# A change to a kernel

A Trainium2 kernel in Tile. Each change is traced through the code before it is run; then its result is given, and at the end why.

## The inputs

The reference program's inputs, by name, type and shape:

~~~text
L0_attn_hidden_states: float32 [16, 256, 256]
L0_attn_Wr: float32 [2048, 256]
L0_attn_Wk: float32 [2048, 256]
L0_attn_Wv: float32 [2048, 256]
L0_attn_Wo: float32 [256, 2048]
L0_attn_time_decay: float32 [16, 128]
L0_attn_time_first: float32 [16, 128]
L0_attn_time_mix_k: float32 [1, 1, 256]
L0_attn_time_mix_v: float32 [1, 1, 256]
L0_attn_time_mix_r: float32 [1, 1, 256]
L0_ffn_wq_gate: int32 [704, 256]
L0_ffn_s_gate: float32 [704]
L0_ffn_wq_up: int32 [704, 256]
L0_ffn_s_up: float32 [704]
L0_ffn_wq_down: int32 [256, 704]
L0_ffn_s_down: float32 [256]
L1_attn_w_qa: float32 [192, 256]
L1_attn_q_a_ln_w: float32 [192]
L1_attn_w_qb: float32 [3072, 192]
L1_attn_w_kva: float32 [128, 256]
L1_attn_kv_a_ln_w: float32 [64]
L1_attn_w_kvb: float32 [4096, 64]
L1_attn_w_o: float32 [256, 2048]
L1_ffn_router_w: float32 [32, 256]
L1_ffn_e_bias: float32 [32]
L1_ffn_W_gate: float32 [32, 256, 128]
L1_ffn_W_up: float32 [32, 256, 128]
L1_ffn_W_down: float32 [32, 128, 256]
L1_ffn_shared_gate: float32 [256, 256]
L1_ffn_shared_up: float32 [256, 256]
L1_ffn_shared_down: float32 [256, 256]
~~~

## The kernel

This version passes the check below. Parts that the changes do not touch are left out, as marked.

~~~python
from contextlib import ExitStack
import numpy as np
import concourse.bass as bass
import concourse.tile as tile
from concourse import mybir
from concourse._compat import with_exitstack
F32 = mybir.dt.float32
I32 = mybir.dt.int32
U32 = mybir.dt.uint32
AF = mybir.ActivationFunctionType
ALU = mybir.AluOpType
AX = mybir.AxisListType
PSUM = bass.MemoryType.PSUM
DRAM = bass.MemoryType.DRAM
P = 128
D = 256
DC = D // P
S = 256
BLK = 512
NTT = BLK // P
NH = 16
# ... lines 22 to 24 left out
QLR, KVLR, DN, DR, DV = 192, 64, 128, 64, 128
DQ = DN + DR
QR = QLR - P
E, I, K, NG, TKG, NSH = 32, 128, 4, 8, 3, 2
EPG = E // NG
ROUTE_SCALE = 2.5
LN_EPS, RMS_EPS = 1e-5, 1e-6
MASKED = -1e30
TAKEN = -3e38
FAR = 65536.0
CONST_COLS = {
    "ident": P,
    "mask": 3 * P,
    "before": P,
    "q_cos": BLK,
    "q_sin": BLK,
    "k_cos": NTT * DR,
    "k_sin": NTT * DR,
# ... lines 43 to 52 stand in the diff
    c["ident"] = np.eye(P)
    later = np.where(p[None, :] > p[:, None], MASKED, 0.0)
    c["mask"] = np.concatenate([later, np.zeros((P, P)), later], 1)
    c["before"] = p[:, None] < p[None, :]
    half = DR // 2
    f = np.float32
    inv_freq = f(1.0) / f(10000.0) ** (np.arange(0, DR, 2, dtype=f) / f(DR))
    freqs = np.outer(np.arange(S, dtype=f), inv_freq)
    cos, sin = np.cos(freqs), np.sin(freqs)
    q_cos, q_sin = np.ones((P, S)), np.zeros((P, S))
    q_cos[KVLR : KVLR + half] = q_cos[KVLR + half :] = cos.T
    q_sin[KVLR : KVLR + half] = sin.T
    q_sin[KVLR + half :] = -sin.T
    c["q_cos"], c["q_sin"] = np.tile(q_cos, 2), np.tile(q_sin, 2)
    k_cos = np.concatenate([cos, cos], 1).reshape(S // P, P, DR)
    k_sin = np.concatenate([-sin, sin], 1).reshape(S // P, P, DR)
    for name, a in (("k_cos", k_cos), ("k_sin", k_sin)):
        c[name] = np.tile(a, (NTT * P // S, 1, 1)).transpose(1, 0, 2).reshape(P, -1)
# ... lines 71 to 77 stand in the diff
    nc = tc.nc
    T = out.shape[0]
    NB = T // BLK
    NT = T // P
    half = cap // 2
    slots = E * cap
    keep = ctx.enter_context(tc.tile_pool(name="keep", bufs=1))
    dram = ctx.enter_context(tc.tile_pool(name="dram", bufs=1, space=DRAM))
    small = ctx.enter_context(tc.tile_pool(name="small", bufs=4))
    n_const = sum(CONST_COLS.values())
    const = keep.tile([P, n_const], F32, name="const")
    cst, at = {}, 0
    for name, n in CONST_COLS.items():
        cst[name] = const[:, at : at + n]
        at += n
    ident = cst["ident"]
    nhalf = keep.tile([P, 8], F32, name="nhalf")
    nc.gpsimd.memset(nhalf, -0.5)
    ones = keep.tile([P, P], F32, name="ones")
    nc.gpsimd.memset(ones, 1.0)
    zeros = keep.tile([P, D], F32, name="zeros")
    nc.gpsimd.memset(zeros, 0.0)
    xs = [keep.tile([P, NTT, XW], F32, name=f"xs{b}") for b in range(NB)]
# ... lines 101 to 108 stand in the diff
        t = small.tile([P, n], F32, tag=f"rs{n}", name="rs_t")
        nc.vector.tensor_scalar(t, src, mult, eps, ALU.mult, ALU.add)
        last_of["pow"] = nc.gpsimd.tensor_tensor(dst, t, nhalf[:, :n], ALU.pow).ins
    def moments(ys):
        n = len(ys)
        mv = small.tile([P, n, 2], F32, tag=f"mv{n}", name="mv")
        for i, y in enumerate(ys):
            st = small.tile([P, 6], F32, tag="bn", name="bn")
            nc.vector.bn_stats(st, y)
            nc.vector.bn_aggr(mv[:, i, :], st)
        rstd = small.tile([P, n], F32, tag=f"rstd{n}", name="rstd")
        rsqrt(rstd, mv[:, :, 1], 1.0, LN_EPS)
        return mv, rstd
    def normalize(ys, dsts, mv, rstd, eng=nc.vector):
        if eng is nc.scalar:
            shift = small.tile([P, len(ys)], F32, tag=f"shift{len(ys)}", name="shift")
            nc.vector.scalar_tensor_tensor(shift, mv[:, :, 0], -1.0, rstd, ALU.mult, ALU.mult)
        for i, (y, dst) in enumerate(zip(ys, dsts)):
            if eng is nc.scalar:
                nc.scalar.activation(
                    dst, y, AF.Identity, bias=shift[:, i : i + 1], scale=rstd[:, i : i + 1]
                )
            else:
                nc.vector.tensor_scalar(
                    dst, y, mv[:, i, 0:1], rstd[:, i : i + 1], ALU.subtract, ALU.mult
# ... lines 134 to 136 left out
    def transposed(b, pool, psum, tag, name="xT"):
        xT = pool.tile([P, DC, BLK], F32, tag=name, name="xT")
        for c in range(DC):
            ps = psum.tile([P, BLK], F32, tag=tag, name="xT_ps")
            for tt in range(NTT):
                nc.tensor.transpose(
                    ps[:, tt * P : (tt + 1) * P], x_t[b * NTT + tt][:, c * P : (c + 1) * P], ident
                )
            nc.scalar.copy(xT[:, c, :], ps)
        return xT
    def added(b, o_ps):
        x = x_t[b * NTT : (b + 1) * NTT]
        for tt in range(NTT):
            nc.vector.tensor_tensor(x[tt], o_ps[tt], x[tt], ALU.add)
# ... lines 151 to 156 left out
    def glu(xT, wg, wu, chunks, pool, psum, tag):
        hT = pool.tile([P, len(chunks), BLK], F32, tag="hT", name="hT")
        for i, (f, n) in enumerate(chunks):
# ... lines 160 to 170 left out
            sg = pool.tile([P, BLK], F32, tag="sg", name="sg", bufs=2)
# ... lines 172 to 176 left out
        for i, (_, n) in enumerate(chunks):
# ... lines 178 to 184 left out
    def dequantized(pool, name, w):
# ... lines 186 to 188 left out
        rows = [(c, min(P, wq.shape[0] - c)) for c in range(0, wq.shape[0], P)]
        for i, (c, n) in enumerate(rows):
            q = pool.tile([P, HID], I32, tag="wq", name="wq", bufs=2)[:n, :n_out]
            nc.scalar.dma_start(out=q, in_=wq[c : c + n, :])
            nc.vector.scalar_tensor_tensor(
                w[:n, i, :], q, -ZERO_POINT, sc[:n, :], ALU.add, ALU.mult
            )
    with ExitStack() as ph:
        wp = ph.enter_context(tc.tile_pool(name="w0", bufs=1))
        pio = ph.enter_context(tc.tile_pool(name="io0", bufs=2))
        pm = ph.enter_context(tc.tile_pool(name="mix0", bufs=2))
        phd = ph.enter_context(tc.tile_pool(name="head0", bufs=2))
        ps_p = ph.enter_context(tc.tile_pool(name="ps_p", bufs=4, space=PSUM))
        ps_o = ph.enter_context(tc.tile_pool(name="ps_o", bufs=1, space=PSUM))
        mixes = wp.tile([P, 3 * DC], F32, name="mixes")
# ... lines 204 to 210 left out
        nc.scalar.activation(decay, decay, AF.Exp, scale=-1.0)
        rest = wp.tile([P, 3 * DC], F32, name="rest")
        nc.vector.tensor_scalar(rest, mixes, -1.0, 1.0, ALU.mult, ALU.add)
        def load_xT(b):
            xb = pio.tile([P, DC, 2, S + 1], F32, tag="xb", name="xb")
            nc.gpsimd.memset(xb[:, :, :, 0:1], 0.0)
            for c in range(DC):
                nc.sync.dma_start(
                    out=xb[:, c, :, 1:],
                    in_=a["xT"][c * P : (c + 1) * P, b * BLK : (b + 1) * BLK].rearrange(
                        "p (s t) -> p s t", s=2
                    ),
                )
            return xb
        def load_x(b):
# ... lines 226 to 233 stand in the diff
        for n in ("Wk", "Wr", "Wv"):
            w3[n] = wp.tile([P, DC, NH * P], F32, name=f"w_{n}")
        w_o = wp.tile([P, NH, D], F32, name="w_o")
        for h in range(0, NH, 2):
            for n in ("Wk", "Wr", "Wv"):
                nc.sync.dma_start(
                    out=w3[n][:, :, h * P : (h + 2) * P],
                    in_=a[n][:, h * P : (h + 2) * P].rearrange("(c p) o -> p c o", p=P),
                )
            nc.sync.dma_start(
                out=w_o[:, h : h + 2, :],
# ... lines 245 to 247 left out
        def mixed(xb):
            got = []
            for j in range(3):
                xm = pm.tile([P, DC, BLK], F32, tag=f"xm{j}", name="xm")
                for c in range(DC):
                    at = j * DC + c
                    t = pm.tile([P, 2, S], F32, tag="mt", name="mt")
                    nc.scalar.activation(
                        t, xb[:, c, :, 1:], AF.Copy, scale=mixes[:, at : at + 1]
                    )
                    nc.vector.scalar_tensor_tensor(
                        xm[:, c, :].rearrange("p (s t) -> p s t", s=2),
                        xb[:, c, :, :S],
                        rest[:, at : at + 1],
                        t,
                        ALU.mult,
                        ALU.add,
                    )
                got.append(xm)
            return got
        def project(name, xm, h):
            ps = ps_p.tile([P, BLK], F32, tag="proj", name="proj")
            for c in range(DC):
                nc.tensor.matmul(
# ... lines 272 to 275 left out
                    stop=(c == DC - 1),
# ... lines 277 to 279 left out
        def head(xms, h):
# ... lines 281 to 290 left out
            st = phd.tile([P, 2, S], F32, tag="st", name="st")
            nc.gpsimd.memset(st[:, :, 0:1], 0.0)
            for s in range(2):
                nc.vector.tensor_tensor_scan(
                    st[:, s, 1:],
                    decay[:, h : h + 1].to_broadcast([P, S - 1]),
                    kv[:, s, : S - 1],
                    0.0,
                    ALU.mult,
                    ALU.add,
                )
            su = phd.tile([P, BLK], F32, tag="su", name="su")
            nc.vector.scalar_tensor_tensor(
# ... lines 304 to 306 left out
                st.rearrange("p s t -> p (s t)"),
                ALU.mult,
                ALU.add,
            )
            wkv = phd.tile([P, BLK], F32, tag="wkv", name="wkv", bufs=3)
            nc.gpsimd.tensor_tensor(wkv, su, r_sb, ALU.mult)
            return wkv
        def out_project(os, wkv, h):
            for tt in range(NTT):
                nc.tensor.matmul(
                    os[tt],
# ... lines 318 to 323 left out
        def behind():
            b, h, wkv, os = waiting.pop(0)
            out_project(os, wkv, h)
            if h == NH - 1:
                added(b, os)
        xms = mixed(xb0)
        for b in range(NB):
            if b + 1 < NB:
                nxt = load_xT(b + 1)
            sp_last = load_x(b)
            if b == 1:
                with tc.issue_after(sp_last):
                    nc.sync.dma_start(
# ... lines 337 to 348 stand in the diff
                    xms_next = mixed(nxt)
                wkv = head(xms, h)
                while len(waiting) >= 2:
                    behind()
                if os is None:
                    os = [
# ... lines 355 to 369 stand in the diff
                        dequantized(wq, "up", w_up)
                        dequantized(wq, "down", w_down)
            if b + 1 < NB:
                xms = xms_next
        while waiting:
            behind()
    w1 = ctx.enter_context(tc.tile_pool(name="w1", bufs=1, reuse_waits="tile"))
    w_router = w1.tile([P, DC, E], F32, name="w_router")
    e_bias = w1.tile([P, E], F32, name="e_bias")
    sh_gate = w1.tile([P, DC, NSH * I], F32, name="sh_gate")
    sh_up = w1.tile([P, DC, NSH * I], F32, name="sh_up")
    sh_down = w1.tile([P, NSH, D], F32, name="sh_down")
    mo = ctx.enter_context(tc.tile_pool(name="moe", bufs=1, reuse_waits="tile"))
    mo_x = ctx.enter_context(tc.tile_pool(name="x3", bufs=3, reuse_waits="tile"))
    mo_h = ctx.enter_context(tc.tile_pool(name="h3", bufs=3, reuse_waits="tile"))
    att = ExitStack()
    w2 = att.enter_context(tc.tile_pool(name="w2", bufs=1, reuse_waits="tile"))
    w_lat = w2.tile([P, DC, QLR + KVLR + DR], F32, name="w_lat")
    w_q = w2.tile([P, NH, P], F32, name="w_q")
    w_qr = w2.tile([P, NH // 2, P], F32, name="w_qr")
    w_ov = w2.tile([P, NH // 2, D], F32, name="w_ov")
    q_ln = w2.tile([P, 2], F32, name="q_ln")
    kv_ln = w2.tile([P, KVLR], F32, name="kv_ln")
    def load_expert(e):
        w = we.tile([P, 3 * D], F32, tag="w", name="w_e")
        nc.sync.dma_start(out=w, in_=a["W_experts"][e])
        return w
    pl = att.enter_context(tc.tile_pool(name="lat", bufs=2, reuse_waits="tile"))
    k_cos = cst["k_cos"].rearrange("p (t d) -> p t d", t=NTT)
    k_sin = cst["k_sin"].rearrange("p (t d) -> p t d", t=NTT)
    HR = DR // 2
# ... lines 401 to 403 left out
    def latents(b, psum, tag):
        xT = transposed(b, mo_x, psum, tag)
        yield
# ... lines 407 to 409 left out
        for tt in range(NTT):
            ps = psum.tile([P, BLK], F32, tag=tag, name="lat_ps")[:, : QLR + KVLR + DR]
            for c in range(DC):
# ... lines 413 to 421 left out
            for k, (lo, n) in enumerate(((0, QLR), (QLR, KVLR))):
                nc.scalar.activation(
# ... lines 424 to 426 left out
                    accum_out=ss[:, k, tt : tt + 1],
# ... lines 428 to 434 left out
        for tt in range(NTT):
            scale = rms[:, 0, tt : tt + 1]
            nc.scalar.activation(cq[:, tt, :P], lat[:, tt, :P], AF.Copy, scale=scale)
            nc.scalar.activation(
# ... lines 439 to 441 left out
                scale=scale,
# ... lines 443 to 469 left out
        ps = psum.tile([P, BLK], F32, tag=tag, name="kT_ps")
# ... lines 471 to 475 left out
    with ExitStack() as ph:
        wt = ph.enter_context(tc.tile_pool(name="wt", bufs=1, reuse_waits="tile"))
# ... lines 478 to 502 left out
        for h in (0, NH // 2):
            rows = slice(h * P, (h + NH // 2) * P)
# ... lines 505 to 509 left out
        with ExitStack() as ff:
            ph_ = ff.enter_context(tc.tile_pool(name="h1", bufs=2, reuse_waits="tile"))
            ps_t = ff.enter_context(tc.tile_pool(name="ps_t", bufs=2, space=PSUM))
            ps_g = ff.enter_context(tc.tile_pool(name="ps_g", bufs=4, space=PSUM))
            ps_d = ff.enter_context(tc.tile_pool(name="ps_d", bufs=2, space=PSUM))
            def finish_ffn(b, hT):
                os = []
# ... lines 517 to 522 left out
            def products(part):
                wqb, wo1 = halves[part]
                pairs = range(part * NH // 4, (part + 1) * NH // 4)
                for pair in pairs:
# ... lines 527 to 540 left out
                    nc.vector.tensor_copy(w_q[:, 2 * pair : 2 * pair + 2, :KVLR], ps)
                    nc.vector.tensor_copy(w_qr[:, pair, :KVLR], ps_r)
                for pair in pairs:
                    ps = ps_t.tile([P, BLK], F32, tag="t", name="wo_ps")[:, :D]
                    for k in range(2):
                        h = 2 * pair + k
                        nc.tensor.matmul(
                            ps[k * KVLR : (k + 1) * KVLR, :],
                            lhsT=wkvb[:, h, 1, :],
                            rhs=wo1[:, h - part * NH // 2, :],
# ... lines 551 to 553 left out
                    nc.scalar.copy(w_ov[:, pair, :], ps)
            last = None
            xT = transposed(0, mo_x, ps_t, "t")
            for b in range(NB):
                hT = glu(xT, w_gate, w_up, HID_CH, ph_, ps_g, "g")
                if b + 1 < NB:
                    xT = transposed(b + 1, mo_x, ps_t, "t")
                if last is not None:
                    finish_ffn(*last)
                last = (b, hT)
                if b in (NB - 6, NB - 5):
                    products(b - NB + 6)
                if b == NB - 4:
                    first_latents = latents(0, ps_t, "t")
                if b >= NB - 4:
                    for _ in range(3):
                        next(first_latents, None)
            finish_ffn(*last)
        ffw.close()
    GT = NTT
    carry = mo.tile([P, E], F32, name="carry")
    nc.gpsimd.memset(carry, 0.0)
    riota = cst["riota"]
    N8 = GT * NG
    def tt_(out_, x, y, op):
        nc.vector.tensor_tensor(out_, x, y, op)
    def over(x, n):
        return x.unsqueeze(1).to_broadcast([P, n, E])
    def along(x):
        return x.unsqueeze(2).to_broadcast([P, GT, E])
# ... lines 584 to 590 stand in the diff
    def route(b, psum, tag):
        xT = xTs[b] = transposed(b, mo_x, psum, tag)
        yield
        l_ps = psum.tile([P, BLK], F32, tag=tag, name="l_ps")[:, : GT * E].rearrange(
            "p (t e) -> p t e", t=GT
        )
        for t in range(GT):
            for c in range(DC):
                mm = nc.tensor.matmul(
                    l_ps[:, t, :],
                    lhsT=xT[:, c, t * P : (t + 1) * P],
                    rhs=w_router[:, c, :],
                    start=(c == 0),
                    stop=(c == DC - 1),
                )
        last_of["PE"] = mm.ins
        sco = tl("sco", GT, E)
        nc.scalar.activation(sco, l_ps, AF.Exp, scale=-1.0)
        nc.vector.tensor_scalar(sco, sco, 1.0, None, ALU.add)
        nc.vector.reciprocal(sco, sco)
        yield
        sc = tl("sc", GT, E)
        tt_(sc, sco, over(e_bias, GT), ALU.add)
        v = sc.rearrange("p n (g a b) -> p (n g) a b", a=2, b=2)
        hi, lo = tl("hi", N8, 2), tl("lo", N8, 2)
        tt_(hi, v[:, :, :, 0], v[:, :, :, 1], ALU.max)
        tt_(lo, v[:, :, :, 0], v[:, :, :, 1], ALU.min)
# ... lines 618 to 620 left out
        tt_(m3, lo[:, :, 0], lo[:, :, 1], ALU.max)
        tt_(m2, m2, m3, ALU.max)
        gs = tl("gs", GT, NG)
        tt_(gs.rearrange("p n g -> p (n g)"), m1, m2, ALU.add)
        yield
        mine = gs.unsqueeze(3).to_broadcast([P, GT, NG, NG])
        other = gs.unsqueeze(2).to_broadcast([P, GT, NG, NG])
        tri = cst["tri8"].rearrange("p (i j) -> p i j", i=NG)
        gt, eq8 = tl("gt", GT, NG, NG), tl("eq8", GT, NG, NG)
        tt_(gt, other, mine, ALU.is_gt)
        tt_(eq8, other, mine, ALU.is_equal)
        tt_(eq8, eq8, tri.unsqueeze(1).to_broadcast([P, GT, NG, NG]), ALU.mult)
# ... lines 633 to 688 left out
        slot = tl("slot", K, GT)
# ... lines 690 to 692 left out
    def after(ins, earlier, why):
        tc.add_manual_dep(
            ins,
            earlier.name,
            mybir.DependencyInfo(mybir.DependencyClass.Sync, mybir.DependencyReason.DATA),
            reason=why,
        )
    def scatter(b, which):
        dest = dests[b]
        for t, k in [divmod(j, K) for j in which]:
            put = nc.gpsimd.indirect_dma_start(
                out=xp_d[:, :],
                out_offset=bass.IndirectOffsetOnAxis(ap=dest[:, k, t : t + 1], axis=0),
                in_=xs[b][:, t, :],
                in_offset=None,
                bounds_check=slots - 1,
                oob_is_err=False,
            )
            if scattered:
                tc.declare_no_dep(put.ins, group="scatter", reason="other rows")
            tc.add_to_no_dep_group("scatter", put.ins)
            scattered.append(put.ins)
    def shared_glu(b, psum, tag, hTs, f):
        hTs.append(
            glu(
                xTs[b],
                sh_gate[:, :, f * P : (f + 1) * P],
                sh_up[:, :, f * P : (f + 1) * P],
                [(0, P)],
                mo_h,
                psum,
                tag,
            )
        )
    def shared_down(b, psum, tag, hTs, pair):
        ps = psum.tile([P, BLK], F32, tag=tag, name="sh_ps").rearrange("p (k d) -> p k d", k=2)
        for k in range(2):
            tt = 2 * pair + k
            for f in range(NSH):
                mm = nc.tensor.matmul(
                    ps[:, k, :],
                    lhsT=hTs[f][:, 0, tt * P : (tt + 1) * P],
                    rhs=sh_down[:, f, :],
                    start=(f == 0),
# ... lines 737 to 750 stand in the diff
        pc = ph.enter_context(tc.tile_pool(name="ctx", bufs=2))
        ps_m = ph.enter_context(tc.tile_pool(name="ps_m", bufs=3, space=PSUM))
        ps_s = ph.enter_context(tc.tile_pool(name="ps_s", bufs=2, space=PSUM))
        ps_a = ph.enter_context(tc.tile_pool(name="ps_a", bufs=2, space=PSUM))
        ps_c = ph.enter_context(tc.tile_pool(name="ps_c", bufs=1, space=PSUM))
        NP = NH // 2
        turned = [pq.tile([P, BLK], F32, name=f"turned{i}", bufs=1) for i in range(3)]
        for t in turned:
            nc.gpsimd.memset(t[:KVLR, :], 0.0)
        def queries(cqT, pair):
            pss = []
            for k in range(2):
                ps = ps_m.tile([P, BLK], F32, tag="m", name="q_ps")
                nc.tensor.matmul(
                    ps, lhsT=w_q[:, 2 * pair + k, :], rhs=cqT[:, 0, :], start=True, stop=False
                )
                pss.append(ps)
            for k, ps in enumerate(pss):
                rows = slice(k * QR, (k + 1) * QR)
                nc.tensor.matmul(
                    ps, lhsT=w_qr[rows, pair, :], rhs=cqT[rows, 1, :], start=False, stop=True
                )
            return pss
        def turn(ps, h):
            qT = pq.tile([P, BLK], F32, tag="qT", name="qT")
            qr = turned[h % 3]
            lo, hi = slice(KVLR, KVLR + HR), slice(KVLR + HR, P)
            nc.vector.tensor_tensor(qT, ps, cst["q_cos"], ALU.mult)
            nc.vector.tensor_tensor(qr[lo, :], ps[hi, :], cst["q_sin"][hi, :], ALU.mult)
            nc.vector.tensor_tensor(qr[hi, :], ps[lo, :], cst["q_sin"][lo, :], ALU.mult)
            nc.gpsimd.tensor_tensor(qT, qT, qr, ALU.add)
            return qT
        parts = ((0, P), (P, 3 * P))
        class Softmax:
            def __init__(self):
                self.pr = pa.tile([P, 2, 3 * P], F32, tag="pr", name="pr", bufs=6)
                self.nm = pa.tile([P, 2, 2], F32, tag="nm", name="nm")
                self.rs = pa.tile([P, 2, 2], F32, tag="rs", name="rs")
                self.ps, self.sm = [None, None], [None, None]
            def scores(self, qT, kT, s):
                ps = self.ps[s] = ps_s.tile([P, 3 * P], F32, tag="s", name="s_ps")
                for i, (lo, hi) in enumerate(parts):
# ... lines 793 to 799 left out
            def maxima(self, s):
                sm = self.sm[s] = pa.tile([P, 3 * P], F32, tag="sm", name="sm")
                for i, (lo, hi) in enumerate(parts):
                    nc.vector.tensor_tensor_reduce(
# ... lines 804 to 806 left out
                        scale=-(DQ**-0.5),
# ... lines 808 to 810 left out
                        accum_out=self.nm[:, s, i : i + 1],
                    )
            def exps(self, s):
                for i, (lo, hi) in enumerate(parts):
                    nc.scalar.activation(
# ... lines 816 to 819 left out
                        scale=-1.0,
                        accum_out=self.rs[:, s, i : i + 1],
# ... lines 822 to 857 left out
        def output(b, half, s):
            cT = cTs[b, half]
            ps = ps_m.tile([P, BLK], F32, tag="m", name="o_ps").rearrange("p (k d) -> p k d", k=2)
            for k in range(2):
                at = (2 * s + k) * P
# ... lines 863 to 870 left out
            x2 = xs[b][:, 2 * s : 2 * s + 2, :D]
            nc.vector.tensor_tensor(x2, ps, x2, ALU.add)
        lats, routes, norms, sh_hTs = {}, {}, {}, {}
        def shared(b, part):
            if 0 <= b < SH_EARLY:
                if part < 2:
                    shared_glu(b, ps_m, "m", sh_hTs.setdefault(b, []), part)
                else:
                    shared_down(b, ps_m, "m", sh_hTs[b], part - 2)
        def step_latents(b):
            if b < NB:
                if b not in lats:
                    lats[b] = latents(b, ps_m, "m")
                next(lats[b])
        def step_route(b):
            if b >= 0:
                if b not in routes:
                    routes[b] = route(b, ps_m, "m")
                next(routes[b], None)
        def first_place(b, p):
            last = b - 1
            if p == 3 and last >= 0:
                x = x_t[last * NTT : (last + 1) * NTT]
                normalize(x, x, *norms.pop(last), eng=nc.scalar)
            if p == 4:
                step_latents(b + 1)
            if p >= 5:
                step_route(last)
            if p == 0:
                step_route(last - 1)
        def second_place(b, p):
            last = b - 1
            if p < 2:
                step_route(last - 1)
            if 3 <= p:
                step_route(last)
            if p == 4:
                step_latents(b + 1)
            if p <= 5 or p == 7:
                step_latents(b + 2 if p == 7 else b + 1)
            if p in (1, 2) and last >= 0:
                output(last, 1, p - 1)
                if p == 2:
                    norms[last] = moments(x_t[last * NTT : (last + 1) * NTT])
            if p in (5, 6):
                output(b, 0, p - 5)
# ... lines 917 to 926 stand in the diff
        NS = NB * NP
        engines = {nc.tensor.engine, nc.vector.engine, nc.scalar.engine, nc.gpsimd.engine}
        with tc.manual_schedule(engines=engines):
            qTs, sms = {}, {}
            step_latents(1)
            for n in range(-2, NS + 1):
                b, p = divmod(n, NP)
                todo = scatters(b - 2, p)
                def one_scatter():
                    if todo:
                        scatter(todo[0][0], [todo.pop(0)[1]])
# ... lines 938 to 940 left out
                if scored is not None:
                    kT = latent[scored // NP][2]
                    heads = sms[scored] = [Softmax(), Softmax()]
                    qT2 = qTs.pop(scored)
# ... lines 945 to 956 left out
                if seen is not None:
                    pair = sms.pop(seen)
                    kf = latent[seen // NP][1]
                    part, j = divmod(seen % NP, NP // 2)
                    if j == 0:
                        cT = cTs[seen // NP, part] = pc.tile(
                            [P, NP // 2, BLK], F32, tag="cT", name="cT"
                        )
                    c_ps = ps_c.tile([P, 2, S], F32, tag="c", name="c_ps")
                    aTs0 = keys_first(pair, 0)
                if asked is not None:
                    qTs[asked] = [turn(ps, 2 * asked + k) for k, ps in enumerate(q_ps)]
# ... lines 969 to 972 left out
                if seen is not None:
                    contexts(c_ps, *aTs0, kf, 0)
                    aTs1 = keys_first(pair, 1)
# ... lines 976 to 986 left out
                    nc.scalar.copy(cT[:, j, :], c_ps.rearrange("p s t -> p (s t)"))
                one_scatter()
            step_route(NB - 2)
            last = NB - 1
            for s in range(2):
                output(last, 1, s)
            x = x_t[last * NTT :]
            layernorm(x, x)
    att.close()
    AHEAD = 26
# ... lines 997 to 1147 stand in the diff
            nm = pg.tile([P, NTT], F32, tag="nm", name="nm")
            nc.vector.scalar_tensor_tensor(nm, mv[:, :, 0], -1.0, rstd, ALU.mult, ALU.mult)
# ... lines 1150 to 1161 stand in the diff
    v = {n: np.asarray(x) for n, x in inputs.items()}
    x = v["L0_attn_hidden_states"]
    B, T = x.shape[0], x.shape[0] * x.shape[1]
    cap = -(-(T * 5) // (4 * E))
    def columns(n, p):
        return v[n].reshape(-1, p).T
    def rows(w):
        return w.reshape(E, DC, P, I).transpose(0, 2, 1, 3).reshape(E, P, DC * I)
    c = constants()
    c["expert"] = np.tile(np.arange(E) * cap, (P, 1))
    q_ln = v["L1_attn_q_a_ln_w"].reshape(-1)
    w_qb = v["L1_attn_w_qb"].reshape(NH, DQ, QLR)
    given = {
        "const": np.concatenate([c[n].reshape(P, -1) for n in CONST_COLS], 1).astype(np.float32),
        "x": x.reshape(T, D),
        "xT": x.reshape(T, D).T,
        "Wr": v["L0_attn_Wr"].T,
        "Wk": v["L0_attn_Wk"].T,
        "Wv": v["L0_attn_Wv"].T,
        "Wo": v["L0_attn_Wo"].T,
        "time_decay": v["L0_attn_time_decay"].T,
        "time_first": v["L0_attn_time_first"].T,
        "mixes": np.concatenate([columns(f"L0_attn_time_mix_{n}", P) for n in "kvr"], 1),
        "wq_gate": v["L0_ffn_wq_gate"].T,
        "wq_up": v["L0_ffn_wq_up"].T,
        "wq_down": v["L0_ffn_wq_down"].T,
# ... lines 1188 to 1190 left out
        "w_qa": v["L1_attn_w_qa"].T,
        "w_kva": v["L1_attn_w_kva"].T,
        "q_a_ln_w": np.stack([q_ln[:P], np.tile(q_ln[P:], 2)], 1),
        "kv_a_ln_w": v["L1_attn_kv_a_ln_w"],
        "w_qb_nope": w_qb[:, :DN].reshape(NH * DN, QLR),
        "w_qb_pe": w_qb[:, DN:].reshape(NH * DR, QLR).T,
        "w_kvb": v["L1_attn_w_kvb"],
        "w_o": v["L1_attn_w_o"].T,
        "router_w": v["L1_ffn_router_w"].T,
        "e_bias": v["L1_ffn_e_bias"],
        "W_experts": np.concatenate([rows(v["L1_ffn_W_gate"]), rows(v["L1_ffn_W_up"]), v["L1_ffn_W_down"]], 2),
        "shared_gate": v["L1_ffn_shared_gate"].T,
        "shared_up": v["L1_ffn_shared_up"].T,
# ... lines 1204 to 1217 left out
~~~

## The check

Each version is built for the chip and then run in the instruction-level simulator with its race detector on. The run must end, and the outputs must be finite and agree with the reference within bounds. A version can fail by a data race, a semaphore race, a deadlock, NaN or inf, wrong values, a read of memory that it has not written, or a refusal by the build. The simulator fills memory that was never written with NaN and refuses most reads of bytes that still belong to an earlier tile. Tile gives a tile its slot at its first write; tiles of one tag take their slots in the order in which the code first writes them, while other ready work may be reordered; a deadlock over slots is found when the kernel is built. The race detector takes semaphore waits and drains, with what follows from them, as order. Queue order serves between TensorE's matmuls and transposes, except in the row-tile case below; on another engine it does not order a compute instruction's write after an earlier compute instruction's read, whatever the distance. It also counts as data races, when nothing orders them, two engines on one PSUM bank and 32-partition quadrant, reads included; two matmuls from different row tiles of one tiling mode into one bank and quadrant; and two Pool instructions in which different Q7 cores both read or both write the same 16 partitions, the cores being counted from each operand's start partition. A wait on an engine's compute instruction covers its earlier compute instructions. Most reads of SBUF or PSUM bytes last written under another tensor's name are refused, padding included.

## Change 1, to the kernel above

~~~diff
--- before.py
+++ after.py
@@ -43,10 +43,9 @@
     "tri8": NG * NG,
     "riota": E,
     "expert": E,
-    "token": 1,
+    "row": K,
 }
-NSUM = 3
-XW = D + 2 * K + 1
+XW = D + 3 * K + 1
 def constants():
     p = np.arange(P)
     c = {}
@@ -71,7 +70,7 @@
     g = np.arange(NG)
     c["tri8"] = np.tile((g[None, :] < g[:, None]).reshape(1, -1), (P, 1))
     c["riota"] = np.tile(E - np.arange(E), (P, 1))
-    c["token"] = p
+    c["row"] = p[:, None] * NTT * K + np.arange(K)
     return c
 @with_exitstack
 def seq_postln_kernel(ctx: ExitStack, tc: tile.TileContext, a: dict, out: bass.AP, cap: int):
@@ -101,8 +100,9 @@
     x_t = [xs[i // NTT][:, i % NTT, :D] for i in range(NT)]
     empty = keep.tile([half, XW], F32, name="empty")
     nc.gpsimd.memset(empty, 0.0)
+    nc.gpsimd.memset(empty[:, XW - 1 :], FAR)
     xp_d = dram.tile([slots, XW], F32, name="xp_d")
-    sums = [dram.tile([T + P, D], F32, name=f"sum{s}") for s in range(NSUM)]
+    res_d = dram.tile([K * T, D], F32, name="res_d")
     last_of = {}
     def rsqrt(dst, src, mult, eps):
         n = dst.shape[-1]
@@ -226,8 +226,13 @@
             for i in range(b * NTT, (b + 1) * NTT):
                 got = nc.sync.dma_start(out=x_t[i], in_=a["x"][i * P : (i + 1) * P, :])
                 nc.gpsimd.tensor_scalar(
-                    xs[b][:, i % NTT, XW - 1 :], cst["token"], float(i * P), None, ALU.add
-                )
+                    xs[b][:, i % NTT, D + 2 * K : D + 3 * K],
+                    cst["row"],
+                    float(b * BLK * K + i % NTT * K),
+                    None,
+                    ALU.add,
+                )
+            nc.gpsimd.memset(xs[b][:, :, XW - 1 :], 0.0)
             return got.ins
         xb0 = load_xT(0)
         w3 = {}
@@ -337,12 +342,11 @@
                         out=xp_d.rearrange("(n p) d -> p n d", p=half),
                         in_=empty.unsqueeze(1).to_broadcast([half, slots // half, XW]),
                     )
-                    for sum_ in sums[1:]:
+                    for k in range(K):
                         nc.sync.dma_start(
-                            out=sum_.rearrange("(n p) d -> p n d", p=P),
-                            in_=zeros.unsqueeze(1).to_broadcast([P, NT + 1, D]),
+                            out=res_d[k * T : (k + 1) * T, :].rearrange("(p n) d -> p n d", p=P),
+                            in_=zeros.unsqueeze(1).to_broadcast([P, NT, D]),
                         )
-                    nc.sync.dma_start(out=sums[0][T:, :], in_=zeros)
             os = None
             for h in range(NH):
                 if h == NH // 2 and b + 1 < NB:
@@ -355,15 +359,6 @@
                         ps_o.tile([P, D], F32, tag=f"o{tt}", name="o_ps") for tt in range(NTT)
                     ]
                 waiting.append((b, h, wkv, os))
-                if b == 0 and h == 6:
-                    nc.vector.tensor_scalar(
-                        empty[:, XW - 1 :],
-                        cst["token"][:half, :],
-                        1.0,
-                        float(T),
-                        ALU.mult,
-                        ALU.add,
-                    )
                 if b == 0 and h == 12:
                     with tc.tile_pool(name="wq", bufs=1) as wq, tc.issue_after(act_last[0]):
                         dequantized(wq, "gate", w_gate)
@@ -584,7 +579,8 @@
     def per_choice(x):
         return x.unsqueeze(1).to_broadcast([P, K, GT, E])
     ROUTE_PARTS = 11
-    SH_EARLY = 3
+    ROUTE_PIECES = 12
+    SH_EARLY = 2
     xTs, dests, scattered = {}, {}, []
     def tl(name, *shape):
         return mo.tile([P, *shape], F32, tag=name, name=name)
@@ -737,14 +733,8 @@
                     stop=(f == NSH - 1),
                 )
         last_of["PE"] = mm.ins
-        acc = mo_h.tile([P, 2, D], F32, tag="acc", name="acc", bufs=2)
-        last_of["DVE"] = nc.vector.tensor_tensor(
-            acc, ps, xs[b][:, 2 * pair : 2 * pair + 2, :D], ALU.add
-        ).ins
-        at = (b * NTT + 2 * pair) * P
-        nc.sync.dma_start(
-            out=sums[0][at : at + 2 * P, :].rearrange("(t p) d -> p t d", p=P), in_=acc
-        )
+        x2 = xs[b][:, 2 * pair : 2 * pair + 2, :D]
+        last_of["DVE"] = nc.vector.tensor_tensor(x2, ps, x2, ALU.add).ins
     with ExitStack() as ph:
         pq = ph.enter_context(tc.tile_pool(name="q2", bufs=6))
         pa = ph.enter_context(tc.tile_pool(name="att", bufs=4))
@@ -917,10 +907,10 @@
             if p == 7:
                 shared(last, 0)
             if p == 0:
+                shared(last - 2, 3)
                 shared(last - 1, 1)
-            if p == 4:
+            if p == 6:
                 shared(last - 1, 2)
-                shared(last - 1, 3)
         def scatters(b, p):
             lo = 3 * (p - 2)
             return [(b, j) for j in range(max(lo, 0), min(lo + 3, GT * K))] if b >= 0 else []
@@ -997,151 +987,178 @@
     exp = ExitStack()
     we = exp.enter_context(tc.tile_pool(name="we", bufs=AHEAD, reuse_waits="tile"))
     experts = [load_expert(e) for e in range(AHEAD)]
+    def shared_pieces(b, psum, tag):
+        if b != NB - 1:
+            xTs[b] = transposed(b, mo_x, psum, tag)
+            yield
+        hTs = []
+        for f in range(NSH):
+            shared_glu(b, psum, tag, hTs, f)
+            yield
+        for pair in range(2):
+            shared_down(b, psum, tag, hTs, pair)
+            yield
     with ExitStack() as ph:
         ps_t = ph.enter_context(tc.tile_pool(name="ps_t3", bufs=8, space=PSUM))
-        sh_hTs = {}
-        def behind_last(f, *args):
+        parts_ = [p for b in range(SH_EARLY, NB - 1) for p in [shared_pieces(b, ps_t, "t")] * 5]
+        routing = route(NB - 1, ps_t, "t")
+        def behind_last(it):
             with ExitStack() as order:
                 if "PE" in last_of:
                     order.enter_context(tc.issue_after(last_of["PE"]))
-                return f(*args)
-        def shared_up(b):
-            if b != NB - 1:
-                xTs[b] = transposed(b, mo_x, ps_t, "t")
-            sh_hTs[b] = []
-            for f in range(2):
-                shared_glu(b, ps_t, "t", sh_hTs[b], f)
-        def shared_rest(b):
-            for pair in range(2):
-                shared_down(b, ps_t, "t", sh_hTs[b], pair)
+                next(it, None)
+        def pieces(n):
+            for _ in range(n):
+                behind_last(parts_.pop(0))
         del last_of["PE"]
-        behind_last(shared_up, SH_EARLY)
-        behind_last(shared_rest, SH_EARLY)
+        pieces(2)
         with tc.issue_after(last_of["pow"]):
             scatter(NB - 2, range(GT * K))
-        routing = route(NB - 1, ps_t, "t")
         for _ in range(ROUTE_PARTS - 1):
-            behind_last(next, routing)
-        behind_last(shared_up, SH_EARLY + 1)
-        behind_last(shared_rest, SH_EARLY + 1)
-        behind_last(shared_up, SH_EARLY + 2)
-        behind_last(next, routing, None)
+            behind_last(routing)
+        pieces(ROUTE_PIECES)
+        behind_last(routing)
         scatter(NB - 1, range(GT * K))
-        behind_last(shared_rest, SH_EARLY + 2)
-        for b in range(SH_EARLY + 3, NB):
-            behind_last(shared_up, b)
-            behind_last(shared_rest, b)
+        pieces(len(parts_))
     with ExitStack() as ph:
         pe = ph.enter_context(tc.tile_pool(name="exp", bufs=4))
-        ps_t = ph.enter_context(tc.tile_pool(name="ps_t4", bufs=3, space=PSUM))
-        ps_g = ph.enter_context(tc.tile_pool(name="ps_g4", bufs=3, space=PSUM))
+        ps_t = ph.enter_context(tc.tile_pool(name="ps_t4", bufs=2, space=PSUM))
+        ps_g = ph.enter_context(tc.tile_pool(name="ps_g4", bufs=2, space=PSUM))
         ps_d = ph.enter_context(tc.tile_pool(name="ps_d4", bufs=2, space=PSUM))
+        ps_sh = ph.enter_context(tc.tile_pool(name="ps_s4", bufs=2, space=PSUM))
         ph.enter_context(tc.issue_after(last_of["DVE"]))
         ph.enter_context(tc.issue_after(last_of["PE"]))
-        for e in range(E):
-            eg = experts[e][:, :D].rearrange("p (c i) -> p c i", c=DC)
-            eu = experts[e][:, D : 2 * D].rearrange("p (c i) -> p c i", c=DC)
-            ed = experts[e][:, 2 * D :]
-            if e + AHEAD < E:
-                experts.append(load_expert(e + AHEAD))
-            xe = pe.tile([half, 2, XW], F32, tag="xe", name="xe")
-            rows = slice(e * cap, (e + 1) * cap)
-            got = nc.sync.dma_start(
-                out=xe, in_=xp_d[rows, :].rearrange("(s p) d -> p s d", s=2)
-            )
-            for put in scattered:
-                after(got.ins, put, "a slot's row")
-            ws = pe.tile([half, 2], F32, tag="ws", name="ws", bufs=8)
-            wk = pe.tile([half, 2, K], F32, tag="wk", name="wk")
-            to = pe.tile([half, 2], U32, tag="to", name="to", bufs=E)
-            for s in range(2):
-                nc.vector.scalar_tensor_tensor(
-                    wk[:, s, :],
-                    xe[:, s, D + K : D + 2 * K],
-                    float(E - e),
-                    xe[:, s, D : D + K],
-                    ALU.is_equal,
-                    ALU.mult,
-                    accum_out=ws[:, s : s + 1],
-                )
-            nc.vector.tensor_copy(to, xe[:, :, XW - 1])
-            t_ps = ps_t.tile([P, DC, cap], F32, tag="t", name="t_ps")
-            for c in range(DC):
+        stored = []
+        class Expert:
+            def __init__(self, e):
+                self.e = e
+                self.w = experts[e]
+                if e + AHEAD < E:
+                    experts.append(load_expert(e + AHEAD))
+                xe = self.xe = pe.tile([half, 2, XW], F32, tag="xe", name="xe")
+                rows = slice(e * cap, (e + 1) * cap)
+                got = nc.sync.dma_start(
+                    out=xe, in_=xp_d[rows, :].rearrange("(s p) d -> p s d", s=2)
+                )
+                for put in scattered:
+                    after(got.ins, put, "a slot's row")
+            def turned(self):
+                xe = self.xe
+                t_ps = ps_t.tile([P, DC, cap], F32, tag="t", name="t_ps")
+                for c in range(DC):
+                    for s in range(2):
+                        nc.tensor.transpose(
+                            t_ps[:, c, s * half : (s + 1) * half],
+                            xe[:, s, c * P : (c + 1) * P],
+                            ident[:half, :half],
+                        )
+                self.xeT = pe.tile([P, DC, cap], F32, tag="xeT", name="xeT")
+                nc.vector.tensor_copy(self.xeT, t_ps)
+                self.ws = pe.tile([half, 2], F32, tag="ws", name="ws")
+                to = pe.tile([half, 2], F32, tag="tof", name="tof")
+                self.to = pe.tile([half, 2], U32, tag="to", name="to", bufs=8)
+                wk = pe.tile([half, 2, 2, K], F32, tag="wk", name="wk")
                 for s in range(2):
-                    nc.tensor.transpose(
-                        t_ps[:, c, s * half : (s + 1) * half],
-                        xe[:, s, c * P : (c + 1) * P],
-                        ident[:half, :half],
-                    )
-            xeT = pe.tile([P, DC, cap], F32, tag="xeT", name="xeT")
-            nc.vector.tensor_copy(xeT, t_ps)
-            gu_ps = ps_g.tile([P, 2, cap], F32, tag="gu", name="gu_ps")
-            for i, w in enumerate((eg, eu)):
-                for c in range(DC):
+                    for i, (lo, sum_) in enumerate(((D, self.ws), (D + 2 * K, to))):
+                        nc.vector.scalar_tensor_tensor(
+                            wk[:, i, s, :],
+                            xe[:, s, D + K : D + 2 * K],
+                            float(E - self.e),
+                            xe[:, s, lo : lo + K],
+                            ALU.is_equal,
+                            ALU.mult,
+                            accum_out=sum_[:, s : s + 1],
+                        )
+                nc.vector.tensor_tensor(self.to, to, xe[:, :, XW - 1], ALU.add)
+            def hidden(self):
+                gu_ps = ps_g.tile([P, 2, cap], F32, tag="gu", name="gu_ps")
+                for i in range(2):
+                    w = self.w[:, i * D : (i + 1) * D].rearrange("p (c i) -> p c i", c=DC)
+                    for c in range(DC):
+                        nc.tensor.matmul(
+                            gu_ps[:, i, :],
+                            lhsT=w[:, c, :],
+                            rhs=self.xeT[:, c, :],
+                            start=(c == 0),
+                            stop=(c == DC - 1),
+                        )
+                sg = pe.tile([P, cap], F32, tag="sg", name="sg")
+                nc.scalar.activation(sg, gu_ps[:, 0, :], AF.Silu)
+                self.he = pe.tile([P, cap], F32, tag="he", name="he")
+                nc.vector.tensor_tensor(self.he, sg, gu_ps[:, 1, :], ALU.mult)
+            def result(self):
+                d_ps = ps_d.tile([P, 2, D], F32, tag="d", name="d_ps")
+                for s in range(2):
                     nc.tensor.matmul(
-                        gu_ps[:, i, :],
-                        lhsT=w[:, c, :],
-                        rhs=xeT[:, c, :],
-                        start=(c == 0),
-                        stop=(c == DC - 1),
-                    )
-            sg = pe.tile([P, cap], F32, tag="sg", name="sg")
-            nc.scalar.activation(sg, gu_ps[:, 0, :], AF.Silu)
-            he = pe.tile([P, cap], F32, tag="he", name="he")
-            nc.vector.tensor_tensor(he, sg, gu_ps[:, 1, :], ALU.mult)
-            d_ps = ps_d.tile([P, 2, D], F32, tag="d", name="d_ps")
-            for s in range(2):
-                nc.tensor.matmul(
-                    d_ps[:half, s, :],
-                    lhsT=he[:, s * half : (s + 1) * half],
-                    rhs=ed,
-                    start=True,
-                    stop=True,
-                )
-            ye = pe.tile([half, 2, D], F32, tag="ye", name="ye", bufs=8)
-            nc.scalar.activation(ye[:, 0, :], d_ps[:half, 0, :], AF.Copy, scale=ws[:, 0:1])
-            nc.vector.tensor_scalar(ye[:, 1, :], d_ps[:half, 1, :], ws[:, 1:2], None, ALU.mult)
-            for s in range(2):
-                nc.gpsimd.indirect_dma_start(
-                    out=sums[(2 * e + s) % NSUM][:, :],
-                    out_offset=bass.IndirectOffsetOnAxis(ap=to[:, s : s + 1], axis=0),
-                    in_=ye[:, s, :],
-                    in_offset=None,
-                    bounds_check=T + P - 1,
-                    oob_is_err=True,
-                    compute_op=ALU.add,
-                )
+                        d_ps[:half, s, :],
+                        lhsT=self.he[:, s * half : (s + 1) * half],
+                        rhs=self.w[:, 2 * D :],
+                        start=True,
+                        stop=True,
+                    )
+                ye = pe.tile([half, 2, D], F32, tag="ye", name="ye", bufs=8)
+                for s in range(2):
+                    nc.scalar.activation(
+                        ye[:, s, :], d_ps[:half, s, :], AF.Copy, scale=self.ws[:, s : s + 1]
+                    )
+                for s in range(2):
+                    put = nc.gpsimd.indirect_dma_start(
+                        out=res_d[:, :],
+                        out_offset=bass.IndirectOffsetOnAxis(ap=self.to[:, s : s + 1], axis=0),
+                        in_=ye[:, s, :],
+                        in_offset=None,
+                        bounds_check=K * T - 1,
+                        oob_is_err=False,
+                    )
+                    if stored:
+                        tc.declare_no_dep(put.ins, group="store", reason="other rows")
+                    tc.add_to_no_dep_group("store", put.ins)
+                    stored.append(put.ins)
+        own = shared_pieces(NB - 1, ps_sh, "s")
+        with tc.manual_schedule(engines=engines):
+            now = {}
+            for n in range(E + 2):
+                if n < E:
+                    now[n] = Expert(n)
+                    now[n].turned()
+                if 0 <= n - 1 < E:
+                    now[n - 1].hidden()
+                if 0 <= n - 2:
+                    now.pop(n - 2).result()
+                if n % 5 == 3:
+                    next(own, None)
     exp.close()
     with ExitStack() as ph:
         pg = ph.enter_context(tc.tile_pool(name="comb", bufs=3, reuse_waits="tile"))
         ps_y = ph.enter_context(tc.tile_pool(name="ps_y", bufs=8, space=PSUM))
         H = NTT // 2
         for b in range(NB):
-            parts_ = []
-            rows = slice(b * BLK, (b + 1) * BLK)
-            for s in (1, 0, 2):
-                part = pg.tile([P, NTT, D], F32, tag=f"part{s}", name="part", bufs=NB)
-                nc.sync.dma_start(out=part, in_=sums[s][rows, :].rearrange("(p t) d -> p t d", p=P))
-                parts_.append(part)
-            y = parts_[2]
+            rows = slice(b * BLK * K, (b + 1) * BLK * K)
+            res = pg.tile([P, NTT, K, D], F32, tag="res", name="res", bufs=4)
+            res_b = res_d[rows, :].rearrange("(p t k) d -> p t k d", p=P, t=NTT)
             os = pg.tile([P, NTT, D], F32, tag="os", name="os")
             mv = pg.tile([P, NTT, 2], F32, tag="mv", name="mv")
             for pair in range(H):
+                two = slice(H * pair, H * pair + H)
+                got = nc.sync.dma_start(out=res[:, two], in_=res_b[:, two])
+                for put in stored:
+                    after(got.ins, put, "a result")
+                y = res[:, two, K - 1, :]
+                nc.gpsimd.tensor_tensor(y, y, xs[b][:, two, :D], ALU.add)
                 ps = ps_y.tile([P, H, D], F32, tag="y", name="y_ps")
-                for k in range(H):
-                    for s in range(2):
+                for i in range(H):
+                    for k in range(K - 1):
                         nc.tensor.matmul(
-                            ps[:, k, :],
+                            ps[:, i, :],
                             lhsT=ident,
-                            rhs=parts_[s][:, H * pair + k, :],
-                            start=(s == 0),
-                            stop=(s == 1),
+                            rhs=res[:, H * pair + i, k, :],
+                            start=(k == 0),
+                            stop=(k == K - 2),
                         )
-                two = slice(H * pair, H * pair + H)
-                nc.vector.tensor_tensor(y[:, two, :], ps, parts_[2][:, two, :], ALU.add)
+                nc.vector.tensor_tensor(y, ps, y, ALU.add)
                 for t in range(H * pair, H * pair + H):
                     st = pg.tile([P, 6], F32, tag="bn", name="bn")
-                    nc.vector.bn_stats(st, y[:, t, :])
+                    nc.vector.bn_stats(st, res[:, t, K - 1, :])
                     nc.vector.bn_aggr(mv[:, t, :], st)
             rstd = pg.tile([P, NTT], F32, tag="rstd", name="rstd")
             rsqrt(rstd, mv[:, :, 1], 1.0, LN_EPS)
@@ -1150,12 +1167,13 @@
             for t in range(NTT):
                 nc.scalar.activation(
                     os[:, t, :],
-                    y[:, t, :],
+                    res[:, t, K - 1, :],
                     AF.Identity,
                     bias=nm[:, t : t + 1],
                     scale=rstd[:, t : t + 1],
                 )
-            nc.scalar.dma_start(out=out[rows, :].rearrange("(p t) d -> p t d", p=P), in_=os)
+            at = slice(b * BLK, (b + 1) * BLK)
+            nc.scalar.dma_start(out=out[at, :].rearrange("(t p) d -> p t d", p=P), in_=os)
 def kernel(**inputs):
     import concourse.bacc as bacc
     from concourse.bass_utils import run_bass_kernel_spmd
~~~

### Trace

1. The hunks, in order.
 - Constants: `"token": 1` becomes `"row": K`, `XW = D + 3 * K + 1` = 269, and `NSUM` goes.
 - `empty` gets `FAR` in its last column. `sums` become `res_d [K*T, D]`.
 - `load_x` writes K row numbers per tile plus a zero flag column.
 - The zero fill covers `res_d` by four DMAs. The DVE write of `empty` goes.
 - `SH_EARLY` is 2. `shared_down` adds in place into `xs[b]`, and `acc` goes.
 - Shared parts 2 and 3 move to other places.
 - The tail of the shared and routing work becomes generators.
 - The expert loop becomes a three-stage pipeline under `manual_schedule`, with PSUM pools 2+2+2+2 and plain scatters into `res_d`.
 - The combine reads `res`, adds `xs` on Pool, sums three choices on PE and one on DVE, and writes `out` as `(t p)`.

2. Size of T. `empty` has `half` partitions, so half ≤ 128 and cap ≤ 257. With cap = ceil(5T/128), T stays below 6600. T = 4096 serves as the example: NB = 8, cap = 160, half = 80, slots = 5120. `FAR` = 65536 exceeds K*T-1 = 16383, and exceeds it for every admissible T.

3. Row numbers. `c["row"]` gives 16p + k, and the Pool add gives `b * BLK * K + i % NTT * K`, so row = 2048b + 16p + 4t + k. For b=0, t=0, p=0 it is 0..3. For b=3, t=2, p=5 it is 6144+80+8+k. The last is 14336+2032+12+3 = 16383. The combine view `"(p t k) d -> p t k d"` has the same strides. `xs[b][:, t]` at partition p is token 512b+128t+p, and `out` is written as `"(t p) d -> p t d"`, so the layouts agree. All the numbers are exact in fp32.

4. Is every column of a scattered row written? D columns come from the x load, D..D+2K from routing (left-out lines, whose read side `D : D + K` and `D + K : D + 2 * K` keeps its place), D+2K..D+3K from the Pool add, and column 268 from the memset. An empty slot's key is 0, while `float(E - self.e)` runs 32..1, so both sums are 0 and `to` = 65536. With `oob_is_err=False` that row is skipped. A real slot matches exactly one choice, so its row is unique, and no two stores name one row.

5. Is `res_d` written before it is read? Each fill covers T rows as `(p n)` with n = NT = 32, and k = 0..3 covers all 16384, so dropped choices read zero. The first store keeps its dependency on the fills. Later stores drop only edges within group "store", and they follow the first on Pool, whose sequencer waits before issuing it. The xp_d fill reads `empty` after two Pool memsets, both starting at partition 0.

6. The in-place add: can `shared_down` change x before `scatter` has sent it? The edited lines follow directly in `second_place`, where `last = b - 1`. For block c, part 2 runs at (c+2, 6) and part 3 at (c+3, 0). Scatters of c run at (c+2, 2..7): p=2 takes j 0-2, p=3 3-5, p=4 6-8, p=5 9-11, p=6 12-14, p=7 15. Part 2 changes t = 0, 1, which is j 0..7, all sent by p=4. Part 3 changes t = 2, 3, all sent by p=7. The number of `one_scatter()` calls per place stands partly in left-out lines, unchanged. The DVE write is traced after the DMA reads, and Tile makes it wait for their completion.

7. Is x[c] still needed otherwise? Routing transposes it at (c+1, 3), and the eleven steps end by (c+2, 1): 3+5 in block c+1, then 1+2. For blocks 0 and 1, whose parts 2 and 3 run at these places, nothing printed reads it later except the scatters of step 6 and the combine.

8. `hT` has three slots. At (3, 0) blocks 0 and 1 hold hT0, hT1 and hT0. `shared(last - 2, 3)` is written before `shared(last - 1, 1)`, so block 0's pair is finished before the fourth tile is first written. Reversed lines would have locked only if block 0's `shared_down` matmuls had to wait for that fourth tile's write; this order does not lock.

9. The tail. `parts_` holds 5 entries for each of blocks 2..6, 25 in all: 2, then 12, then 11. Block 6's adds are the last entries, after `scatter(NB - 2, ...)`. Block 7's adds lie in the expert phase, after `scatter(NB - 1, ...)`. Does holding `xTs[7]` lock `mo_x` with three slots? Slots come from a free pool, so two remain for blocks 3..6, and each of those is released after its second glu. That closes.

10. Last shared block: four `next` calls are needed. `n % 5 == 3` for n < 34 gives 3, 8, 13, 18, 23, 28, 33, which is seven. Blocks 0..7 are therefore each added once. glu on one chunk needs a gate and an up tile, and `ps_sh` has two; its body is left out.

11. PSUM: t_ps and gu_ps take 2*160*4 = 1280 bytes, d_ps 2048 and the shared tile 2048, one bank each, 8 banks in all. In gu_ps, DVE reads only after ACT's `sg`, so the two reads do not collide. In d_ps each matmul is a whole group; the second start clears bits, not data, as the Trainium skill's PSUM page states. gu_ps and the combine finish one accumulation group before starting the next in the bank.

12. Pipeline, n = 0: turned(0). n = 2: turned(2), hidden(1), result(0). n = 33: result(31). `ws` lives over three iterations with four slots, `xeT` and `he` over two. `to` has eight and waits for its stores. `load_expert(26)` is traced before expert 0 is used and waits for its slot; can it block the sync queue ahead of xe(0)? The manual set has tensor, vector, scalar and gpsimd only, so sync work remains free to be reordered and xe(0) goes first. On each manual engine every producer is traced before its consumer, so no cycle of data dependencies appears.

13. Operands. `self.to` is a DVE add of two fp32 SBUF inputs, both starting at partition 0, with integer output; the values are whole numbers. `wk[:, i, s, :]` is [80, 4], matching its inputs. `shared_down` has one PSUM input. The Pool combine add reads SBUF only. The `ye` copies run on ACT with a [80, 1] scale. The indirect store has 256 columns on both sides.

14. Combine. Each `res[:, two]` load gets `after(got.ins, put, ...)` for all 64 stores, so it does not depend on issue order. PE sums k = 0..2 with start at 0 and stop at `K - 2` = 2. k = 3 has x and the shared output added on Pool, and DVE adds the PSUM sum to it. Tile orders Pool before DVE on those bytes. All four choices and x count once.

15. Space. `res` is 16384*4 = 65536 bytes against 3*8*4096 = 98304 before. `xs` grows by 8*4*4*4 = 512 bytes, const by 12 and `empty` by 16. `acc` frees 4096 in the attention phase. The first phase's total cannot be formed from the printed lines.

16. Weighing. No fault was found. The riskiest new access is the in-place DVE write of `xs[b]` beside the asynchronous scatter reads, closed by the placement of parts 2 and 3 in step 6 together with Tile's tracked wait. Next come the unordered stores, closed by unique rows and the `after` edges. What remains is the unprinted first-phase space and the builder's treatment of a second manual block. The forecast is a pass.

Verdict before the run: it passes the check (chance of passing: 80 in 100).

### Result

The version passed the check.

## Why change 1 passed

A near version failed with a data race:

~~~text
RaceCondition: Single-core race (core 0)
WRITE(res_d_81) without proper synchronization with prior op WRITE(res_d_81) that updates DMASW3_49 to 272, but this WRITE only waited on DMASW3_49 >= 256. Both are SDMA packets (numbered per (queue, engine) ring, over the whole run, in the order their producers registered them): prior is packet #131 on SWDGE queue 0 (qPoolDynamic) engine 3; current is packet #132 on SWDGE queue 0 (qPoolDynamic) engine 3: same ring (engine 3), but no packet from #131 up to (not including) #132 carries DMB or WB, and a bit on the later packet itself orders nothing before it. Remedy: DMB or WB on the earlier pac [cut]
[cut]
~~~

From that version to this one:

~~~diff
--- before.py
+++ after.py
@@ -101,6 +101,7 @@
     empty = keep.tile([half, XW], F32, name="empty")
     nc.gpsimd.memset(empty, 0.0)
+    nc.gpsimd.memset(empty[:, XW - 1 :], FAR)
     xp_d = dram.tile([slots, XW], F32, name="xp_d")
-    res_d = dram.tile([K * T + P, D], F32, name="res_d")
+    res_d = dram.tile([K * T, D], F32, name="res_d")
     last_of = {}
     def rsqrt(dst, src, mult, eps):
@@ -359,13 +360,4 @@
                     ]
                 waiting.append((b, h, wkv, os))
-                if b == 0 and h == 6:
-                    nc.vector.tensor_scalar(
-                        empty[:, XW - 1 :],
-                        cst["row"][:half, 0:1],
-                        1.0 / (NTT * K),
-                        float(K * T),
-                        ALU.mult,
-                        ALU.add,
-                    )
                 if b == 0 and h == 12:
                     with tc.tile_pool(name="wq", bufs=1) as wq, tc.issue_after(act_last[0]):
@@ -1116,6 +1108,6 @@
                         in_=ye[:, s, :],
                         in_offset=None,
-                        bounds_check=K * T + P - 1,
-                        oob_is_err=True,
+                        bounds_check=K * T - 1,
+                        oob_is_err=False,
                     )
                     if stored:
~~~

Every expert slot's result is scattered into `res_d`, and `tc.declare_no_dep(put.ins, group="store", reason="other rows")` removes the order between the stores. That holds only if no two stores write one row. Real slots carry distinct row numbers b*2048 + 16p + 4t + k. Empty slots carry `FAR` = 65536, above `bounds_check=K * T - 1`, and `oob_is_err=False` skips them, so they write nothing.

The near version gave empty slots the number K*T + p (`cst["row"][:half, 0:1]` is 16p, times 1/16) and allocated P extra rows. Both halves and all experts shared those rows while the declaration called them other rows. Its message reports WRITE against WRITE on `res_d_81`, with a wait of 256 where 272 was needed, one DMA increment of 16 short. The pair is not named; likely it is two stores that both held empty slots at one p.

The deciding rule is in the message, and the Trainium skill's DMA page agrees: sharing a ring or queue does not order two writes. A completion wait does (the message also names DMB or WB on the earlier packet), and the declaration removed that wait. The printed combine loads cover only rows below K*T, so the pad rows look unread and the values unharmed on a chip (not run).

The trace in hindsight. Step 4 decided it: empty slots get 65536 and are skipped, so "no two stores name one row"; step 2 supplies the bound, and step 14 orders the combine after all 64 stores. Step 16 ranked the in-place add first and the stores second, though the near run broke at the stores. Step 8's "Reversed lines would have locked" was not run and is unproven. Steps 4, 6 and 10 rest partly on left-out lines (routing columns, `one_scatter()` calls, the glu body), and step 12 assumes that sync work stays free under the manual schedule. The pass settles, for the simulator, the open doubts on first-phase space and the second manual block.

To carry over. When scatters are declared independent because they write other rows, check the placeholder rows of empty slots as well as the real ones: they must be distinct or be skipped by the bounds check, even if nobody reads them.
